# A change to a kernel

A Trainium2 kernel in Tile. Each change is traced through the code before it is run; then its result is given, and at the end why.

## The inputs

The reference program's inputs, by name, type and shape:

~~~text
x: float32 [1, 256, 256, 128]
L0_conv_mask: float32 [1, 256, 256]
L0_conv_ln_w: float32 [128]
L0_conv_ln_b: float32 [128]
L0_conv_w_tri: float32 [128, 4]
L0_conv_w_q: float32 [128, 128]
L0_conv_w_k: float32 [128, 128]
L0_conv_w_v: float32 [128, 128]
L0_conv_w_g: float32 [128, 128]
L0_conv_b_g: float32 [128]
L0_conv_w_o: float32 [128, 128]
L0_conv_b_o: float32 [128]
L1_conv_in_proj_w: float32 [512, 128]
L1_conv_conv_w: float32 [256, 1, 3, 3]
L1_conv_conv_b: float32 [256]
L1_conv_x_proj_w: float32 [4, 40, 256]
L1_conv_dt_projs_w: float32 [4, 256, 8]
L1_conv_dt_projs_b: float32 [4, 256]
L1_conv_A_logs: float32 [1024, 16]
L1_conv_Ds: float32 [1024]
L1_conv_ln_w: float32 [256]
L1_conv_ln_b: float32 [256]
L1_conv_out_proj_w: float32 [128, 256]
~~~

## The kernel

This version passes the check below. Parts that the changes do not touch are left out, as marked.

~~~python
import itertools
import math
from contextlib import ExitStack
import numpy as np
import concourse.bass as bass
import concourse.tile as tile
from concourse import mybir
from concourse.masks import make_identity
from concourse._compat import with_exitstack
F32 = mybir.dt.float32
AF = mybir.ActivationFunctionType
ALU = mybir.AluOpType
AX = mybir.AxisListType
PSUM = bass.MemoryType.PSUM
DRAM = bass.MemoryType.DRAM
P = 128
IMG = 256
NT = IMG * IMG
C = 128
NH = 4
HC = 32
DI = 256
NS = 16
DTR = 8
KD = 4
WIN = 8
BW = 64
NSEQ = BW // WIN
SEQ = 2 * WIN * WIN
# ... lines 30 to 35 stand in the diff
    def xy2d(n, x, y):
        d = 0
        s = n // 2
        while s > 0:
            rx = 1 if (x & s) > 0 else 0
            ry = 1 if (y & s) > 0 else 0
            d += s * s * ((3 * rx) ^ ry)
            if ry == 0:
                if rx == 1:
                    x = s - 1 - x
                    y = s - 1 - y
                x, y = y, x
            s //= 2
        return d
    order = np.argsort([xy2d(WIN, x, y) for y in range(WIN) for x in range(WIN)])
    first = [(int(p) // WIN, int(p) % WIN) for p in order]
    return first, [(c, r) for r, c in first]
@with_exitstack
def kernel_body(
    ctx: ExitStack,
    tc: tile.TileContext,
    x: bass.AP,
    mask: bass.AP,
    ln0_w: bass.AP,
    ln0_b: bass.AP,
    w_tri: bass.AP,
    w_q: bass.AP,
    w_k: bass.AP,
    w_v: bass.AP,
    w_g: bass.AP,
    b_g: bass.AP,
    w_o: bass.AP,
    b_o: bass.AP,
    in_proj: bass.AP,
    conv_w: bass.AP,
    conv_b: bass.AP,
    x_proj: bass.AP,
    dt_w: bass.AP,
    dt_b: bass.AP,
    a_log: bass.AP,
    d_skip: bass.AP,
    ln1_w: bass.AP,
    ln1_b: bass.AP,
    out_proj: bass.AP,
    group_mean: bass.AP,
    out: bass.AP,
):
    nc = tc.nc
    dram = ctx.enter_context(tc.tile_pool(name="dram", bufs=1, space=DRAM))
# ... lines 85 to 88 left out
    const = ctx.enter_context(tc.tile_pool(name="const", bufs=1))
    ident = const.tile([P, P], F32, name="ident")
    make_identity(nc, ident)
# ... lines 92 to 95 left out
    one = const.tile([P, 1], F32, name="one")
    nc.vector.memset(one, 1.0)
    stats = const.tile([P, NT // 512, 6], F32, name="stats")
    gn = const.tile([P, 2, 2], F32, name="gn")
    def column(pool, name, src, n=1):
        t = pool.tile([P, n], F32, name=name)
        nc.sync.dma_start(out=t, in_=src)
        return t
    def rsqrt(dst, var):
        nc.scalar.activation(dst, var, AF.Ln, bias=eps)
        nc.scalar.activation(dst, dst, AF.Exp, scale=-0.5)
    def group_norm(which):
        with tc.tile_pool(name=f"gn{which}", bufs=1) as sp, tc.tile_pool(
            name=f"gnp{which}", bufs=1, space=PSUM
        ) as pp:
            mv = sp.tile([P, 2], F32, name="mv")
            nc.vector.bn_aggr(mv, stats.rearrange("p n s -> p (n s)"))
            mg_p = pp.tile([P, 1], F32, name="mg_p")
# ... lines 114 to 127 left out
    with tc.tile_pool(name="st", bufs=3) as sp:
# ... lines 129 to 136 left out
    ga, gb = group_norm(0)
    with tc.tile_pool(name="lnc", bufs=1) as cp, tc.tile_pool(
        name="lnx", bufs=3
    ) as xp, tc.tile_pool(name="lnt", bufs=3) as tp, tc.tile_pool(
        name="lnp", bufs=2, space=PSUM
    ) as pp:
        avg = cp.tile([P, P], F32, name="avg")
        nc.vector.memset(avg, 1.0 / C)
        lw = column(cp, "lw", ln0_w)
        lb = column(cp, "lb", ln0_b)
# ... lines 147 to 150 left out
        for i in range(NT // CH):
# ... lines 152 to 155 left out
            for j in range(CH // 512):
                cols = slice(j * 512, (j + 1) * 512)
                xg = tp.tile([P, 512], F32, name="xg")
                nc.gpsimd.tensor_scalar(xg, xt[:, cols], ga, gb, ALU.mult, ALU.add)
                mean = pp.tile([P, 512], F32, name="mean")
                nc.tensor.matmul(mean, avg, xg, start=True, stop=True)
                xc = tp.tile([P, 512], F32, name="xc")
                nc.vector.tensor_sub(xc, xg, mean)
                sq = tp.tile([P, 512], F32, name="sq")
                nc.scalar.activation(sq, xc, AF.Square)
                var = pp.tile([P, 512], F32, name="var")
                nc.tensor.matmul(var, avg, sq, start=True, stop=True)
                rs = tp.tile([P, 512], F32, name="rs")
# ... lines 169 to 176 left out
    with tc.tile_pool(name="atc", bufs=1) as cp, tc.tile_pool(
        name="atx", bufs=3
    ) as xp, tc.tile_pool(name="att", bufs=2) as tp, tc.tile_pool(
        name="ats", bufs=3
    ) as wp, tc.tile_pool(name="atps", bufs=2, space=PSUM) as ps_s, tc.tile_pool(
        name="atpt", bufs=2, space=PSUM
    ) as ps_t, tc.tile_pool(name="atpm", bufs=2, space=PSUM) as ps_m:
# ... lines 184 to 188 left out
        for t, src in ((wq, w_q), (wk, w_k), (wv, w_v), (wg, w_g), (wo, w_o)):
# ... lines 190 to 200 left out
        for pr in range(IMG // 2):
# ... lines 202 to 226 left out
            g_p = ps_m.tile([P, 512], F32, name="g_p", tag="m")
            nc.tensor.matmul(g_p, wg, xn, start=True, stop=True)
            ge = tp.tile([P, 512], F32, name="ge")
            nc.scalar.activation(ge, g_p, AF.Exp, bias=nbg, scale=-1.0)
            nc.gpsimd.tensor_scalar(ge, ge, 1.0, 1.0, ALU.add, ALU.mult)
            gate = tp.tile([P, 512], F32, name="gate")
            nc.vector.reciprocal(gate, ge)
            o_p = ps_m.tile([P, 512], F32, name="o_p", tag="m")
            for r in range(2):
                row = slice(r * IMG, (r + 1) * IMG)
                for hp in range(2):
                    sc = ps_s.tile([P, 2, 2, IMG], F32, name="sc")
                    for mc in range(2):
                        m0 = r * IMG + mc * P
                        for hh in range(2):
                            base = (2 * hp + hh) * HC
                            nc.tensor.matmul(
                                sc[:, hh, mc, :],
                                qs[base : base + HC, m0 : m0 + P],
                                ks[base : base + HC, row],
# ... lines 247 to 249 left out
                    at = wp.tile([P, 4, IMG], F32, name="at")
                    nc.vector.tensor_add(
                        at,
# ... lines 253 to 255 left out
                    nc.gpsimd.tensor_add(
                        at, at, mb[:, row].unsqueeze(1).to_broadcast([P, 4, IMG])
                    )
                    nmax = wp.tile([P, 4], F32, name="nmax")
                    nc.vector.tensor_reduce(nmax, at, AX.X, ALU.max, negate=True)
                    den = wp.tile([P, 4], F32, name="den")
                    for j in range(4):
                        nc.scalar.activation(
                            at[:, j, :],
                            at[:, j, :],
                            AF.Exp,
                            bias=nmax[:, j : j + 1],
# ... lines 268 to 270 left out
                    nc.vector.reciprocal(rden, den)
                    nc.gpsimd.tensor_mul(
                        at, at, rden.unsqueeze(2).to_broadcast([P, 4, IMG])
                    )
                    for hh in range(2):
                        base = (2 * hp + hh) * HC
                        aT_p = ps_t.tile([P, 2, IMG], F32, name="aT_p")
                        for n in range(2):
                            for mc in range(2):
                                nc.tensor.transpose(
                                    aT_p[:, n, mc * P : (mc + 1) * P],
                                    at[:, 2 * hh + mc, n * P : (n + 1) * P],
                                    ident,
# ... lines 284 to 287 left out
                        else:
                            nc.scalar.copy(aT, aT_p)
                        for n in range(2):
                            nc.tensor.matmul(
                                o_p[base : base + HC, row],
                                vs[:, r, n, base : base + HC],
                                aT[:, n, :],
                                start=(n == 0),
                                stop=(n == 1),
                            )
            og = tp.tile([P, 512], F32, name="og")
            nc.vector.tensor_mul(og, o_p, gate)
            y_p = ps_m.tile([P, 512], F32, name="y_p", tag="m")
            nc.tensor.matmul(y_p, wo, og, start=True, stop=True)
            nc.vector.scalar_tensor_tensor(xr, y_p, bo, xr, ALU.add, ALU.add)
            nc.vector.bn_stats(stats[:, pr, :], xr)
# ... lines 304 to 315 stand in the diff
    nc.sync.dma_start(out=wconv, in_=conv_w.partition_broadcast(P))
# ... lines 317 to 331 stand in the diff
    lw = column(wts, "lw1", ln1_w, 2)
    lb = column(wts, "lb1", ln1_b, 2)
    bdt = column(wts, "bdt", dt_b, 2 * KD)
    am = column(wts, "am", a_log, 2 * KD * NS)
    nc.scalar.activation(am, am, AF.Exp)
    nc.vector.tensor_scalar(am, am, -1.0, None, ALU.mult)
    dsk = wts.tile([P, 2, KD], F32, name="dsk")
# ... lines 339 to 378 stand in the diff
                r_lo, r_hi = max(y0 - 1, 0), min(y0 + WIN + 1, IMG)
                t = xg[
                    :, hf, r_lo - y0 + 1 : r_hi - y0 + 1, c_lo - x0 + 1 : c_hi - x0 + 1
                ]
                nc.sync.dma_start(out=t, in_=x1_i[:, r_lo:r_hi, c_lo:c_hi])
                inner.append(t)
                if r_lo == y0:
                    nc.gpsimd.memset(xg[:, hf, 0, :], 0.0)
                if r_hi == y0 + WIN:
                    nc.gpsimd.memset(xg[:, hf, WIN + 1, :], 0.0)
                if c_lo == x0:
# ... lines 390 to 584 stand in the diff
            for _ in part:
# ... lines 586 to 642 stand in the diff
    from concourse.bass_utils import run_bass_kernel_spmd as _run
    a = {k: np.asarray(v) for k, v in inputs.items()}
    l0 = {k[8:]: v for k, v in a.items() if k.startswith("L0_conv_")}
    l1 = {k[8:]: v for k, v in a.items() if k.startswith("L1_conv_")}
    def halves(v):
        return np.moveaxis(v.reshape(*v.shape[:-1], 2, P), -1, 0)
    blocks = np.arange(P) // 4
    given = {
        "x": a["x"].reshape(NT, C).T,
        "mask": l0["mask"].reshape(1, NT),
        "ln0_w": l0["ln_w"].reshape(C, 1),
        "ln0_b": l0["ln_b"].reshape(C, 1),
        "w_tri": l0["w_tri"],
        "w_q": l0["w_q"],
        "w_k": l0["w_k"],
        "w_v": l0["w_v"],
# ... lines 659 to 663 left out
        "conv_w": l1["conv_w"].reshape(DI, 9).T,
        "conv_b": halves(l1["conv_b"]),
        "x_proj": l1["x_proj_w"].transpose(2, 0, 1),
        "dt_w": l1["dt_projs_w"].transpose(2, 0, 1),
        "dt_b": halves(l1["dt_projs_b"]).reshape(P, 2 * KD),
        "a_log": l1["A_logs"].reshape(KD, 2, P, NS).transpose(2, 0, 1, 3).reshape(P, -1),
        "d_skip": l1["Ds"].reshape(KD, 2, P).transpose(2, 1, 0),
# ... lines 671 to 677 left out
    for name, v in given.items():
        v = np.ascontiguousarray(v)
        arrays[f"in_{name}_dram"] = v
        args.append(
            nc.dram_tensor(
# ... lines 683 to 685 left out
    args.append(nc.dram_tensor("out_0_dram", (C, NT), F32, kind="ExternalOutput").ap())
# ... lines 687 to 691 left out
~~~

## The check

Each version is built for the chip and then run in the instruction-level simulator with its race detector on. The run must end, and the outputs must be finite and agree with the reference within bounds. A version can fail by a data race, a semaphore race, a deadlock, NaN or inf, wrong values, a read of memory that it has not written, or a refusal by the build. The simulator fills memory that was never written with NaN and refuses most reads of bytes that still belong to an earlier tile. Tile gives a tile its slot at its first write; tiles of one tag take their slots in the order in which the code first writes them, while other ready work may be reordered; a deadlock over slots is found when the kernel is built. The race detector takes semaphore waits and drains, with what follows from them, as order. Queue order serves between TensorE's matmuls and transposes, except in the row-tile case below; on another engine it does not order a compute instruction's write after an earlier compute instruction's read, whatever the distance. It also counts as data races, when nothing orders them, two engines on one PSUM bank and 32-partition quadrant, reads included; two matmuls from different row tiles of one tiling mode into one bank and quadrant; and two Pool instructions in which different Q7 cores both read or both write the same 16 partitions, the cores being counted from each operand's start partition. A wait on an engine's compute instruction covers its earlier compute instructions. Most reads of SBUF or PSUM bytes last written under another tensor's name are refused, padding included.

## Change 1, to the kernel above

~~~diff
--- before.py
+++ after.py
@@ -30,6 +30,8 @@
 GS = 4
 GT = GS * SEQ
 NQ = 4
+NBLK = 4
+FLOOR = -40.0
 EPS = 1e-5
 INF = 1e9
 def hilbert_positions():
@@ -304,12 +306,6 @@
             nc.sync.dma_start(out=x1_d[:, toks], in_=xr)
     ga, gb = group_norm(1)
     wts = ctx.enter_context(tc.tile_pool(name="wts", bufs=1))
-    avg = wts.tile([P, P], F32, name="avg1")
-    nc.vector.memset(avg, 1.0 / DI)
-    sel = wts.tile([P, NS, P], F32, name="sel")
-    nc.vector.tensor_copy(
-        sel, ident[:, DTR : DTR + NS].unsqueeze(2).to_broadcast([P, NS, P])
-    )
     win = wts.tile([P, 2 * DI], F32, name="win")
     nc.sync.dma_start(out=win, in_=in_proj)
     wconv = wts.tile([P, 9, DI], F32, name="wconv")
@@ -317,15 +313,25 @@
     nc.vector.tensor_mul(
         wconv, wconv, win[:, 0:DI].unsqueeze(1).to_broadcast([P, 9, DI])
     )
-    wx = wts.tile([P, 2, KD, P], F32, name="wx")
+    wx = wts.tile([P, 2, 2, P], F32, name="wx")
     nc.vector.memset(wx, 0.0)
     for dh in range(2):
+        for k in range(KD):
+            o, back = k % 2, k // 2
+            for at, lo, n in (
+                (32 * back, 0, DTR),
+                (64 + NS * back, DTR, NS),
+                (96 + NS * back, DTR + NS, NS),
+            ):
+                nc.sync.dma_start(
+                    out=wx[:, dh, o, at : at + n],
+                    in_=x_proj[dh * P : (dh + 1) * P, k, lo : lo + n],
+                )
+    wdt = wts.tile([P, 2, DI], F32, name="wdt")
+    for back in range(2):
         nc.sync.dma_start(
-            out=wx[:, dh, :, 0 : DTR + 2 * NS], in_=x_proj[dh * P : (dh + 1) * P]
+            out=wdt[32 * back : 32 * back + DTR], in_=dt_w[:, 2 * back : 2 * back + 2]
         )
-    wdt = wts.tile([P, KD, DI], F32, name="wdt")
-    nc.vector.memset(wdt, 0.0)
-    nc.sync.dma_start(out=wdt[0:DTR], in_=dt_w)
     wout = wts.tile([P, 2, C], F32, name="wout")
     nc.sync.dma_start(out=wout, in_=out_proj.rearrange("(h p) c -> p h c", p=P))
     cb = column(wts, "cb", conv_b, 2)
@@ -339,40 +345,67 @@
     nc.sync.dma_start(out=dsk, in_=d_skip)
     dsum = wts.tile([P, 2], F32, name="dsum")
     nc.vector.tensor_reduce(dsum, dsk, AX.X, ALU.add)
-    orders = hilbert_positions()
-    step_of = [{pos: s for s, pos in enumerate(o)} for o in orders]
-    xp = ctx.enter_context(tc.tile_pool(name="bx", bufs=2))
-    bp = ctx.enter_context(tc.tile_pool(name="bb", bufs=1))
-    gp = ctx.enter_context(tc.tile_pool(name="gg", bufs=2))
-    qp = ctx.enter_context(tc.tile_pool(name="qq", bufs=2))
+    dskip = wts.tile([P, 2, P], F32, name="dskip")
+    for dh in range(2):
+        nc.vector.tensor_scalar(dskip[:, dh], ident, dsum[:, dh : dh + 1], None, ALU.mult)
+    perm = wts.tile([P, 2, P], F32, name="perm")
+    permt = wts.tile([P, 2, P], F32, name="permt")
+    halves_of = ident.rearrange("p (f w) -> p f w", f=2)
+    for o, positions in enumerate(hilbert_positions()):
+        for s, (wy, wx_) in enumerate(positions):
+            nc.vector.tensor_copy(
+                perm[:, o, 2 * s : 2 * s + 2], halves_of[:, :, wy * WIN + wx_]
+            )
+    with tc.tile_pool(name="pmp", bufs=1, space=PSUM) as pp:
+        pt_p = pp.tile([P, 2, P], F32, name="pt_p")
+        for o in range(2):
+            nc.tensor.transpose(pt_p[:, o], perm[:, o], ident)
+        nc.vector.tensor_copy(permt, pt_p)
+    zpool = ctx.enter_context(tc.tile_pool(name="zd", bufs=1, space=DRAM))
+    bdiag = [
+        [
+            zpool.tile([NBLK, P, 64, 8], F32, name=f"z{k}{nh}")
+            for nh in range(2)
+        ]
+        for k in range(KD)
+    ]
+    with tc.tile_pool(name="zz", bufs=1) as sp:
+        zero = sp.tile([P, 512], F32, name="zero")
+        nc.vector.memset(zero, 0.0)
+        for k in range(KD):
+            for nh in range(2):
+                for blk in range(NBLK):
+                    nc.sync.dma_start(
+                        out=bdiag[k][nh][blk].rearrange("p t n -> p (t n)"), in_=zero
+                    )
+    one_p = ctx.enter_context(tc.tile_pool(name="one", bufs=1))
+    two_p = ctx.enter_context(tc.tile_pool(name="two", bufs=2))
+    thr_p = ctx.enter_context(tc.tile_pool(name="thr", bufs=3))
+    for_p = ctx.enter_context(tc.tile_pool(name="for", bufs=4))
     cdr = ctx.enter_context(tc.tile_pool(name="cd", bufs=3, space=DRAM))
+    ps_x = ctx.enter_context(tc.tile_pool(name="psx", bufs=2, space=PSUM))
     ps_y = ctx.enter_context(tc.tile_pool(name="psy", bufs=1, space=PSUM))
-    ps_b = ctx.enter_context(tc.tile_pool(name="psb", bufs=3, space=PSUM))
-    ps_m = ctx.enter_context(tc.tile_pool(name="psm", bufs=2, space=PSUM))
-    ps_f = ctx.enter_context(tc.tile_pool(name="psf", bufs=1, space=PSUM))
+    ps_a = ctx.enter_context(tc.tile_pool(name="psa", bufs=1, space=PSUM))
+    ps_b = ctx.enter_context(tc.tile_pool(name="psb", bufs=1, space=PSUM))
     x1_i = x1_d.rearrange("c (y x) -> c y x", x=IMG)
     out_i = out.rearrange("c (y x) -> c y x", x=IMG)
-    def fill_psum(name):
-        return ps_f.tile([P, WIN, BW], F32, name=name, tag="f")
-    def silu(dst, src, bias=0.0):
-        nc.scalar.activation(dst, src, AF.Identity, bias=bias)
-        e = gp.tile([P, WIN, BW], F32, name="e")
-        nc.scalar.activation(e, dst, AF.Exp, scale=-1.0)
-        nc.gpsimd.tensor_scalar(e, e, 1.0, 1.0, ALU.add, ALU.mult)
-        yield
-        nc.vector.reciprocal(e, e)
-        nc.gpsimd.tensor_mul(dst, dst, e)
-        yield
+    da_tiles = [one_p.tile([P, GS, NQ, SEQ], F32, name=f"da{i}") for i in range(3)]
+    da_edge = [None] * 3
+    def side(name):
+        return ps_a.tile([P, 512], F32, name=name, tag="a")
+    def fill(name):
+        return ps_b.tile([P, 512], F32, name=name, tag="b")
     class Band:
         def __init__(self, index):
             wr, cb_ = divmod(index, IMG // BW)
             self.x0 = cb_ * BW
             self.y0 = [hf * (IMG // 2) + wr * WIN for hf in range(2)]
-            self.xs = [None, None]
-            self.ysb = [None, None]
+            self.xct = [None, None]
+            self.gated = None
+            self.ysb = {}
         def load(self):
             x0 = self.x0
-            self.xg = xg = xp.tile([P, 2, WIN + 2, BW + 2], F32, name="xg")
+            self.xg = xg = two_p.tile([P, 2, WIN + 2, BW + 2], F32, name="xg")
             c_lo, c_hi = max(x0 - 1, 0), min(x0 + BW + 1, IMG)
             inner = []
             for hf, y0 in enumerate(self.y0):
@@ -390,195 +423,428 @@
                     nc.gpsimd.memset(xg[:, hf, :, 0:1], 0.0)
                 if c_hi == x0 + BW:
                     nc.gpsimd.memset(xg[:, hf, :, BW + 1 : BW + 2], 0.0)
-            yield
+            for _ in range(4):
+                yield
             for t in inner:
-                nc.gpsimd.tensor_scalar(t, t, ga, gb, ALU.mult, ALU.add)
+                nc.scalar.activation(t, t, AF.Identity, bias=gb, scale=ga)
                 yield
         def conv(self):
-            self.xc = xp.tile([P, 2, 2, WIN, BW], F32, name="xc")
-            for hf in range(2):
-                for dh in range(2):
-                    cv_p = fill_psum("cv_p")
+            self.xc = two_p.tile([P, 2, NSEQ, 2, WIN * WIN], F32, name="xc")
+            for dh in range(2):
+                for hf in range(2):
+                    cv_p = fill("cv_p")
                     for tap in range(9):
                         dy, dx = divmod(tap, 3)
                         nc.tensor.matmul(
                             cv_p,
                             wconv[:, tap, dh * P : (dh + 1) * P],
-                            self.xg[:, hf, dy : dy + WIN, dx : dx + BW],
+                            self.xg[:, hf, dy : dy + WIN, dx : dx + BW].rearrange(
+                                "p y (s x) -> p s y x", x=WIN
+                            ),
                             start=(tap == 0),
                             stop=(tap == 8),
                         )
-                    yield from silu(self.xc[:, dh, hf], cv_p, cb[:, dh : dh + 1])
-        def order(self, o):
-            self.xs[o] = xs = bp.tile([P, 2, NSEQ, SEQ], F32, name=f"xs{o}")
-            for s, (wy, wx_) in enumerate(orders[o]):
-                nc.gpsimd.tensor_copy(
-                    xs[:, :, :, 2 * s : 2 * s + 2],
-                    self.xc[:, :, :, wy, wx_::WIN].rearrange("p d f w -> p d w f"),
+                        yield
+                    b = cb[:, dh : dh + 1]
+                    e = two_p.tile([P, 512], F32, name="e")
+                    nc.vector.tensor_scalar(e, cv_p, b, FLOOR, ALU.add, ALU.max)
+                    yield
+                    logistic(e)
+                    yield
+                    nc.vector.scalar_tensor_tensor(
+                        self.xc[:, dh, :, hf, :],
+                        cv_p.rearrange("p (s w) -> p s w", s=NSEQ),
+                        b,
+                        e.rearrange("p (s w) -> p s w", s=NSEQ),
+                        ALU.add,
+                        ALU.mult,
+                    )
+                    yield
+        def turn(self):
+            for g in range(NSEQ // GS):
+                self.xct[g] = two_p.tile([P, GS, DI], F32, name="xct")
+                for s2 in range(GS // 2):
+                    t_p = fill("t_p")
+                    for j in range(2):
+                        for dh in range(2):
+                            nc.tensor.transpose(
+                                t_p[:, j * DI + dh * P : j * DI + (dh + 1) * P],
+                                self.xc[:, dh, g * GS + 2 * s2 + j].rearrange(
+                                    "p f w -> p (f w)"
+                                ),
+                                ident,
+                            )
+                    yield
+                    nc.scalar.copy(
+                        self.xct[g][:, 2 * s2 : 2 * s2 + 2].rearrange("p s d -> p (s d)"),
+                        t_p,
+                    )
+                    yield
+        def finish(self, g):
+            if self.gated is None:
+                self.gated = one_p.tile([P, 2, NSEQ, SEQ], F32, name="gated")
+            ysb = [self.ysb[g, o] for o in range(2)]
+            for s2 in range(GS // 2):
+                pair = [g * GS + 2 * s2 + j for j in range(2)]
+                y_p = fill("y_p1")
+                for j, s in enumerate(pair):
+                    yj = y_p[:, j * DI : (j + 1) * DI]
+                    for o in range(2):
+                        nc.tensor.matmul(
+                            yj,
+                            permt[:, o],
+                            ysb[o][:, 2 * s2 + j],
+                            start=(o == 0),
+                            stop=False,
+                            skip_group_check=True,
+                        )
+                    for dh in range(2):
+                        nc.tensor.matmul(
+                            yj[:, dh * P : (dh + 1) * P],
+                            self.xc[:, dh, s].rearrange("p f w -> p (f w)"),
+                            dskip[:, dh],
+                            start=False,
+                            stop=(dh == 1),
+                            skip_group_check=True,
+                        )
+                    yield
+                st = two_p.tile([P, 2, 6], F32, name="st")
+                mv = two_p.tile([P, 2, 2], F32, name="mv")
+                for j in range(2):
+                    nc.vector.bn_stats(st[:, j], y_p[:, j * DI : (j + 1) * DI])
+                for j in range(2):
+                    nc.vector.bn_aggr(mv[:, j], st[:, j])
+                yield
+                rs = two_p.tile([P, 2], F32, name="rs")
+                rsqrt(rs, mv[:, :, 1])
+                nb = two_p.tile([P, 2], F32, name="nb")
+                nc.vector.scalar_tensor_tensor(
+                    nb, mv[:, :, 0], -1.0, rs, ALU.mult, ALU.mult
                 )
-                if s % 8 == 7:
-                    yield
-        def unorder(self):
-            self.y = y = bp.tile([P, 2, 2, WIN, BW], F32, name="y")
-            for wy in range(WIN):
-                for wx_ in range(WIN):
-                    a, b = (
-                        self.ysb[o][:, :, :, 2 * s : 2 * s + 2].rearrange(
-                            "p d w f -> p d f w"
+                yield
+                yn = one_p.tile([P, 2, DI], F32, name="yn")
+                for j in range(2):
+                    nc.scalar.activation(
+                        yn[:, j],
+                        y_p[:, j * DI : (j + 1) * DI],
+                        AF.Identity,
+                        bias=nb[:, j : j + 1],
+                        scale=rs[:, j : j + 1],
+                    )
+                yield
+                w_p = fill("w_p")
+                for dh in range(2):
+                    for j in range(2):
+                        nc.tensor.transpose(
+                            w_p[:, dh * DI + j * P : dh * DI + (j + 1) * P],
+                            yn[:, j, dh * P : (dh + 1) * P],
+                            ident,
                         )
-                        for o in range(2)
-                        for s in (step_of[o][(wy, wx_)],)
-                    )
-                    nc.gpsimd.tensor_add(y[:, :, :, wy, wx_::WIN], a, b)
-                yield
-        def gates(self):
-            self.sz = sz = bp.tile([P, 2, 2, WIN, BW], F32, name="sz")
-            for hf in range(2):
+                yield
+                w = one_p.tile([P, 2, DI], F32, name="w")
                 for dh in range(2):
-                    z_p = fill_psum("z_p")
+                    nc.scalar.activation(
+                        w[:, dh],
+                        w_p[:, dh * DI : (dh + 1) * DI],
+                        AF.Identity,
+                        bias=lb[:, dh : dh + 1],
+                        scale=lw[:, dh : dh + 1],
+                    )
+                yield
+                z_p = fill("z_p")
+                for dh in range(2):
+                    for j, s in enumerate(pair):
+                        nc.tensor.matmul(
+                            z_p[:, dh * DI + j * P : dh * DI + (j + 1) * P],
+                            win[:, DI + dh * P : DI + (dh + 1) * P],
+                            self.xg[
+                                :, :, 1 : 1 + WIN, 1 + s * WIN : 1 + (s + 1) * WIN
+                            ],
+                            start=True,
+                            stop=True,
+                        )
+                yield
+                e = two_p.tile([P, 512], F32, name="e")
+                nc.vector.tensor_scalar(e, z_p, FLOOR, None, ALU.max)
+                yield
+                logistic(e)
+                yield
+                nc.vector.tensor_mul(e, e, z_p)
+                nc.vector.tensor_mul(
+                    self.gated[:, :, pair[0] : pair[0] + 2].rearrange(
+                        "p d s l -> p d (s l)"
+                    ),
+                    w,
+                    e.rearrange("p (d l) -> p d l", d=2),
+                )
+                yield
+        def store(self):
+            cols = slice(self.x0, self.x0 + BW)
+            res = one_p.tile([P, 2, WIN, BW], F32, name="res")
+            for hf, y0 in enumerate(self.y0):
+                nc.sync.dma_start(out=res[:, hf], in_=x1_i[:, y0 : y0 + WIN, cols])
+            for hf, y0 in enumerate(self.y0):
+                o_p = fill("o_p1")
+                for dh in range(2):
                     nc.tensor.matmul(
-                        z_p,
-                        win[:, DI + dh * P : DI + (dh + 1) * P],
-                        self.xg[:, hf, 1 : 1 + WIN, 1 : 1 + BW],
+                        o_p,
+                        wout[:, dh, :],
+                        self.gated[:, dh]
+                        .rearrange("p s (f y x) -> p f y s x", f=2, y=WIN)[:, hf],
+                        start=(dh == 0),
+                        stop=(dh == 1),
+                    )
+                yield
+                rf = res[:, hf].rearrange("p y x -> p (y x)")
+                nc.vector.tensor_add(rf, rf, o_p)
+                yield
+                nc.sync.dma_start(out=out_i[:, y0 : y0 + WIN, cols], in_=res[:, hf])
+    def logistic(e):
+        nc.scalar.activation(e, e, AF.Exp, scale=-1.0)
+        nc.scalar.activation(e, e, AF.Ln, bias=one)
+        nc.scalar.activation(e, e, AF.Exp, scale=-1.0)
+    def token_blocks(t):
+        return t.rearrange("c (p h s t) -> c p h s t", p=2, h=2, s=2)
+    class Job:
+        def __init__(self, band, g, o):
+            self.band, self.g, self.o = band, g, o
+            self.dt = [[None] * 2, [None] * 2]
+            self.du = [[None] * 2, [None] * 2]
+            self.dut = [None, None]
+            self.diag = {}
+            self.cc = {}
+        def u_mm(self, dh):
+            self.u_p = side("u_p")
+            u_v = token_blocks(self.u_p)
+            for s in range(GS):
+                nc.tensor.matmul(
+                    u_v[:, s // 2, :, s % 2],
+                    self.band.xct[self.g][:, s, dh * P : (dh + 1) * P],
+                    perm[:, self.o],
+                    start=True,
+                    stop=True,
+                )
+        def u_ev(self, dh):
+            if dh == 0:
+                self.u = one_p.tile([P, 2, GT], F32, name="u")
+            nc.scalar.copy(self.u[:, dh], self.u_p)
+        def xd_mm(self):
+            self.xd_p = side("xd_p")
+            for dh in range(2):
+                nc.tensor.matmul(
+                    self.xd_p,
+                    wx[:, dh, self.o],
+                    self.u[:, dh],
+                    start=(dh == 0),
+                    stop=(dh == 1),
+                )
+        def xd_ev(self):
+            self.xd = one_p.tile([P, GT], F32, name="xd")
+            nc.scalar.copy(self.xd, self.xd_p)
+        def bt_mm(self):
+            self.c_d = cdr.tile([2 * NS, GT], F32, name="c_d")
+            c_v = self.c_d.rearrange("c (p s h t) -> c p h s t", p=2, s=2, h=2)
+            x_v = token_blocks(self.xd[96:128])
+            for p in range(2):
+                nc.sync.dma_start(out=c_v[:, p], in_=x_v[:, p])
+            self.bt_p = side("bt_p")
+            for i in range(NBLK):
+                nc.tensor.transpose(
+                    self.bt_p[:, i * 32 : (i + 1) * 32],
+                    self.xd[64:96, i * P : (i + 1) * P],
+                    ident[64:96, 64:96],
+                )
+        def bt_ev(self):
+            self.bt = two_p.tile([P, NBLK, 2, NS], F32, name="bt")
+            nc.scalar.copy(
+                self.bt.rearrange("p b k n -> p (b k n)"), self.bt_p[:, 0 : NBLK * 32]
+            )
+        def spread(self):
+            for back in range(2):
+                for nh in range(2):
+                    z = bdiag[self.o + 2 * back][nh]
+                    for s in range(2):
+                        base = z[0, 64 * s]
+                        nc.sync.dma_start(
+                            out=bass.AP(
+                                tensor=base.tensor,
+                                offset=base.offset,
+                                ap=[[520, 64], [P * 512, NBLK], [1, 8]],
+                            ),
+                            in_=self.bt[
+                                64 * s : 64 * s + 64, :, back, nh * 8 : nh * 8 + 8
+                            ],
+                        )
+        def diag_load(self, back, nh):
+            t = two_p.tile([P, NBLK, 64, 8], F32, name="diag")
+            nc.sync.dma_start(
+                out=t, in_=bdiag[self.o + 2 * back][nh].rearrange("b p t n -> p b t n")
+            )
+            self.diag[back, nh] = t
+        def cc_load(self, back, q):
+            t = thr_p.tile([P, NQ, GS, SEQ], F32, name="cc")
+            r = back * NS + q * NQ
+            nc.sync.dma_start(
+                out=t.rearrange("p n s t -> p n (s t)"),
+                in_=self.c_d[r : r + NQ].partition_broadcast(P),
+            )
+            self.cc[back, q] = t
+        def dt_mm(self, back, dh):
+            self.dt_p = side("dt_p")
+            rows = slice(32 * back, 32 * back + DTR)
+            dt_v = self.dt_p.rearrange("c (p s h t) -> c p h s t", p=2, s=2, h=2)
+            x_v = token_blocks(self.xd[rows])
+            for p in range(2):
+                nc.tensor.matmul(
+                    dt_v[:, p],
+                    wdt[rows, self.o, dh * P : (dh + 1) * P],
+                    x_v[:, p],
+                    start=True,
+                    stop=True,
+                )
+        def dt_act(self, back, dh):
+            k = self.o + 2 * back
+            b = bdt[:, 2 * k + dh : 2 * k + dh + 1]
+            self.sp = sp = one_p.tile([P, GT], F32, name="sp")
+            nc.scalar.activation(sp, self.dt_p, AF.Abs, bias=b)
+            nc.scalar.activation(sp, sp, AF.Exp, scale=-1.0)
+            nc.scalar.activation(sp, sp, AF.Ln, bias=one)
+            dt = two_p.tile([P, GT], F32, name=f"dt{dh}")
+            nc.scalar.activation(dt, self.dt_p, AF.Relu, bias=b)
+            self.dt[back][dh] = dt
+        def dt_add(self, back, dh):
+            dt = self.dt[back][dh]
+            nc.gpsimd.tensor_add(dt, dt, self.sp)
+        def du_mul(self, back, dh):
+            du = two_p.tile([P, GT], F32, name=f"du{dh}", bufs=1)
+            nc.gpsimd.tensor_mul(
+                token_blocks(du),
+                self.dt[back][dh].rearrange("c (p s h t) -> c p h s t", p=2, s=2, h=2),
+                token_blocks(self.u[:, dh]),
+            )
+            self.du[back][dh] = du
+        def dut_mm(self, back, p):
+            self.dut_p = side("dut_p")
+            for dh in range(2):
+                for h in range(2):
+                    nc.tensor.transpose(
+                        self.dut_p[:, h * DI + dh * P : h * DI + (dh + 1) * P],
+                        self.du[back][dh][:, (2 * p + h) * P : (2 * p + h + 1) * P],
+                        ident,
+                    )
+        def dut_ev(self, back, p):
+            if p == 0:
+                self.dut[back] = two_p.tile([P, 2, 2, DI], F32, name="dut")
+            nc.scalar.copy(
+                self.dut[back][:, p].rearrange("p h d -> p (h d)"), self.dut_p
+            )
+        def script(self, nxt):
+            return {
+                0: [lambda: self.dt_mm(1, 0), lambda: self.diag_load(0, 1)],
+                1: [lambda: self.dt_act(1, 0)],
+                2: [lambda: self.dt_add(1, 0)],
+                3: [lambda: self.dt_mm(1, 1), lambda: self.du_mul(1, 0)],
+                4: [lambda: self.dt_act(1, 1)],
+                5: [lambda: self.dt_add(1, 1)],
+                6: [lambda: self.du_mul(1, 1)],
+                8: [lambda: self.dut_mm(1, 0), lambda: self.diag_load(1, 0)],
+                9: [lambda: self.dut_ev(1, 0)],
+                10: [lambda: self.dut_mm(1, 1)],
+                11: [lambda: self.dut_ev(1, 1)],
+                16: [lambda: self.diag_load(1, 1)],
+            } | (nxt.own_script() if nxt else {})
+        def own_script(self):
+            return {
+                12: [lambda: self.u_mm(0)],
+                13: [lambda: self.u_ev(0)],
+                14: [lambda: self.u_mm(1)],
+                15: [lambda: self.u_ev(1)],
+                17: [lambda: self.xd_mm()],
+                18: [lambda: self.xd_ev()],
+                19: [lambda: self.bt_mm()],
+                20: [lambda: self.bt_ev(), lambda: self.dt_mm(0, 0)],
+                21: [lambda: self.spread(), lambda: self.dt_act(0, 0)],
+                22: [lambda: self.dt_add(0, 0)],
+                23: [lambda: self.dt_mm(0, 1), lambda: self.du_mul(0, 0)],
+                24: [lambda: self.dt_act(0, 1), lambda: self.diag_load(0, 0)],
+                25: [lambda: self.dt_add(0, 1)],
+                26: [lambda: self.du_mul(0, 1)],
+                27: [lambda: self.dut_mm(0, 0)],
+                28: [lambda: self.dut_ev(0, 0)],
+                29: [lambda: self.dut_mm(0, 1)],
+                30: [lambda: self.dut_ev(0, 1)],
+            }
+    class Unit:
+        def __init__(self, job, back, q, dh, p):
+            self.job, self.back, self.q, self.dh, self.p = job, back, q, dh, p
+        def decay(self, index, half):
+            job, back = self.job, self.back
+            da, k = da_tiles[index % 3], job.o + 2 * back
+            lo, hi, edge = (0, SEQ - 1, SEQ - 1) if back else (1, SEQ, 0)
+            if da_edge[index % 3] != edge:
+                da_edge[index % 3] = edge
+                nc.gpsimd.memset(da[:, :, :, edge], 0.0)
+            dt = job.dt[back][self.dh].rearrange("p (s t) -> p s t", s=GS)
+            for j in (2 * half, 2 * half + 1):
+                a0 = (2 * k + self.dh) * NS + self.q * NQ + j
+                nc.scalar.activation(
+                    da[:, :, j, lo:hi], dt[:, :, lo:hi], AF.Exp, scale=am[:, a0 : a0 + 1]
+                )
+        def input(self):
+            job, p = self.job, self.p
+            diag = job.diag[self.back, self.q // 2]
+            n0 = self.q % 2 * NQ
+            self.b_p = b_p = ps_x.tile([P, 2, NQ, SEQ], F32, name="b_p")
+            for h in range(2):
+                for s in range(2):
+                    rows = slice(64 * s, 64 * s + 64)
+                    nc.tensor.matmul(
+                        b_p[:, s, :, h * 64 : (h + 1) * 64],
+                        job.dut[self.back][rows, p, h, self.dh * P : (self.dh + 1) * P],
+                        diag[rows, 2 * p + h, :, n0 : n0 + NQ].rearrange(
+                            "p t n -> p n t"
+                        ),
                         start=True,
                         stop=True,
                     )
-                    yield from silu(sz[:, dh, hf], z_p)
-        def finish(self):
-            for hf, y0 in enumerate(self.y0):
-                cols = slice(self.x0, self.x0 + BW)
-                res = xp.tile([P, WIN, BW], F32, name="res", bufs=1)
-                nc.sync.dma_start(out=res, in_=x1_i[:, y0 : y0 + WIN, cols])
-                y = [self.y[:, dh, hf] for dh in range(2)]
-                yf = [t.rearrange("p y x -> p (y x)") for t in y]
-                for dh in range(2):
-                    nc.vector.scalar_tensor_tensor(
-                        yf[dh],
-                        self.xc[:, dh, hf].rearrange("p y x -> p (y x)"),
-                        dsum[:, dh : dh + 1],
-                        yf[dh],
-                        ALU.mult,
-                        ALU.add,
-                    )
-                mean = fill_psum("mean1").rearrange("p y x -> p (y x)")
-                for dh in range(2):
-                    nc.tensor.matmul(mean, avg, yf[dh], start=(dh == 0), stop=(dh == 1))
-                yield
-                for dh in range(2):
-                    nc.vector.tensor_sub(yf[dh], yf[dh], mean)
-                yield
-                var = fill_psum("var1").rearrange("p y x -> p (y x)")
-                for dh in range(2):
-                    sq = gp.tile([P, 512], F32, name="sq1", bufs=1)
-                    nc.scalar.activation(sq, yf[dh], AF.Square)
-                    nc.tensor.matmul(var, avg, sq, start=(dh == 0), stop=(dh == 1))
-                rs = gp.tile([P, 512], F32, name="rs1", bufs=1)
-                rsqrt(rs, var)
-                yield
-                for dh in range(2):
-                    nc.vector.scalar_tensor_tensor(
-                        yf[dh], yf[dh], lw[:, dh : dh + 1], rs, ALU.mult, ALU.mult
-                    )
-                for dh in range(2):
-                    nc.vector.scalar_tensor_tensor(
-                        yf[dh],
-                        yf[dh],
-                        lb[:, dh : dh + 1],
-                        self.sz[:, dh, hf].rearrange("p y x -> p (y x)"),
-                        ALU.add,
-                        ALU.mult,
-                    )
-                o_p = fill_psum("o_p1")
-                for dh in range(2):
+        def scan(self, index):
+            self.h = h = for_p.tile([P, 2, NQ, SEQ], F32, name="h")
+            da = da_tiles[index % 3][:, 2 * self.p : 2 * self.p + 2]
+            out_, d0, d1 = (
+                t.rearrange("p s n t -> p (s n t)") for t in (h, da, self.b_p)
+            )
+            if self.back:
+                out_, d0, d1 = out_[:, ::-1], d0[:, ::-1], d1[:, ::-1]
+            nc.vector.tensor_tensor_scan(
+                out=out_, data0=d0, data1=d1, initial=0.0, op0=ALU.mult, op1=ALU.add
+            )
+        def weigh(self):
+            cc = self.job.cc[self.back, self.q][:, :, 2 * self.p : 2 * self.p + 2]
+            nc.gpsimd.tensor_mul(self.h, self.h, cc.rearrange("p n s t -> p s n t"))
+        def reduce(self):
+            job, p = self.job, self.p
+            first = self.back == 0 and self.q == 0 and self.dh == 0
+            if first and p == 0:
+                job.y_p = ps_y.tile([P, GS, DI], F32, name="y_p")
+            last = self.back == 1 and self.q == NS // NQ - 1 and self.dh == 1
+            for s in range(2):
+                for j in range(NQ):
                     nc.tensor.matmul(
-                        o_p, wout[:, dh, :], y[dh], start=(dh == 0), stop=(dh == 1)
-                    )
-                yield
-                nc.vector.tensor_add(res, res, o_p)
-                nc.sync.dma_start(out=out_i[:, y0 : y0 + WIN, cols], in_=res)
-                yield
-    class Step:
-        def __init__(self, band, o, g, back):
-            self.band, self.o, self.back = band, o, back
-            self.seqs = slice(g * GS, (g + 1) * GS)
-            self.k = o + 2 * back
-        def prepare(self):
-            k = self.k
-            u = [
-                self.band.xs[self.o][:, dh, self.seqs, :].rearrange("p w l -> p (w l)")
-                for dh in range(2)
-            ]
-            xd_p = ps_m.tile([P, GT], F32, name="xd_p", tag="m")
-            for dh in range(2):
-                nc.tensor.matmul(
-                    xd_p, wx[:, dh, k, :], u[dh], start=(dh == 0), stop=(dh == 1)
-                )
-            self.xd = xd = gp.tile([P, GT], F32, name="xd")
-            nc.scalar.copy(xd, xd_p)
-            self.c_d = cdr.tile([NS, GT], F32, name="c_d")
-            nc.sync.dma_start(out=self.c_d, in_=xd[DTR + NS : DTR + 2 * NS, :])
-            self.dt, self.du = [], []
-            for dh in range(2):
-                dt_p = ps_m.tile([P, GT], F32, name="dt_p", tag="m")
-                nc.tensor.matmul(
-                    dt_p, wdt[:, k, dh * P : (dh + 1) * P], xd, start=True, stop=True
-                )
-                b = bdt[:, 2 * k + dh : 2 * k + dh + 1]
-                sp = gp.tile([P, GT], F32, name="sp", bufs=1)
-                nc.scalar.activation(sp, dt_p, AF.Abs, bias=b)
-                dt = gp.tile([P, GT], F32, name=f"dt{dh}")
-                nc.scalar.activation(dt, dt_p, AF.Relu, bias=b)
-                nc.scalar.activation(sp, sp, AF.Exp, scale=-1.0)
-                nc.scalar.activation(sp, sp, AF.Ln, bias=one)
-                nc.gpsimd.tensor_add(dt, dt, sp)
-                du = gp.tile([P, GT], F32, name=f"du{dh}")
-                nc.gpsimd.tensor_mul(du, dt, u[dh])
-                self.dt.append(dt)
-                self.du.append(du)
-        def operands(self, q):
-            self.cc = qp.tile([P, NQ, GT], F32, name="cc")
-            nc.sync.dma_start(
-                out=self.cc,
-                in_=self.c_d[q * NQ : (q + 1) * NQ, :].partition_broadcast(P),
-            )
-            self.bb = qp.tile([P, NQ, GT], F32, name="bb")
-            for j in range(NQ):
-                b_p = ps_b.tile([P, GT], F32, name="b_p")
-                nc.tensor.matmul(
-                    b_p, sel[:, q * NQ + j, :], self.xd, start=True, stop=True
-                )
-                nc.scalar.copy(self.bb[:, j, :], b_p)
-        def scan(self, q, dh, y_p):
-            k, back = self.k, self.back
-            da = qp.tile([P, NQ, GT], F32, name="da")
-            for j in range(NQ):
-                a0 = (2 * k + dh) * NS + q * NQ + j
-                nc.scalar.activation(
-                    da[:, j, :], self.dt[dh], AF.Exp, scale=am[:, a0 : a0 + 1]
-                )
-            first = SEQ - 1 if back else 0
-            nc.gpsimd.memset(
-                da.rearrange("p n (w l) -> p n w l", l=SEQ)[:, :, :, first], 0.0
-            )
-            h = qp.tile([P, NQ, GT], F32, name="h")
-            nc.vector.tensor_mul(
-                h, self.bb, self.du[dh].unsqueeze(1).to_broadcast([P, NQ, GT])
-            )
-            hf, daf = (t.rearrange("p n t -> p (n t)") for t in (h, da))
-            if back:
-                hf, daf = hf[:, ::-1], daf[:, ::-1]
-            nc.vector.tensor_tensor_scan(
-                out=hf, data0=daf, data1=hf, initial=0.0, op0=ALU.mult, op1=ALU.add
-            )
-            nc.vector.tensor_mul(h, h, self.cc)
-            for j in range(NQ):
-                n = q * NQ + j
-                nc.tensor.matmul(
-                    y_p,
-                    ident,
-                    h[:, j, :],
-                    start=(back == 0 and n == 0),
-                    stop=(back == 1 and n == NS - 1),
+                        job.y_p[:, 2 * p + s, self.dh * P : (self.dh + 1) * P],
+                        self.h[:, s, j],
+                        ident,
+                        start=(first and s == 0 and j == 0),
+                        stop=(last and s == 1 and j == NQ - 1),
+                        is_transpose=True,
+                        skip_group_check=True,
+                    )
+            if last:
+                if p == 0:
+                    job.ysb = two_p.tile([P, GS, DI], F32, name=f"ysb{job.o}", bufs=1)
+                    job.band.ysb[job.g, job.o] = job.ysb
+                nc.scalar.copy(
+                    job.ysb[:, 2 * p : 2 * p + 2].rearrange("p s d -> p (s d)"),
+                    job.y_p[:, 2 * p : 2 * p + 2].rearrange("p s d -> p (s d)"),
                 )
     def run(*parts):
         for part in parts:
@@ -586,57 +852,73 @@
                 pass
     n_bands = IMG // 2 // WIN * (IMG // BW)
     bands = [Band(i) for i in range(n_bands)]
-    run(bands[0].load(), bands[0].conv(), bands[0].order(0))
-    steps = [
-        Step(b, o, g, back)
-        for b in bands
-        for o in range(2)
-        for g in range(NSEQ // GS)
+    jobs = [Job(b, g, o) for b in bands for g in range(NSEQ // GS) for o in range(2)]
+    units = [
+        Unit(job, back, q, dh, p)
+        for job in jobs
         for back in range(2)
+        for q in range(NS // NQ)
+        for dh in range(2)
+        for p in range(2)
     ]
-    steps[0].prepare()
-    per_band = 2 * (NSEQ // GS) * 2
-    fillers = []
-    for i, step in enumerate(steps):
-        band = step.band
-        b, at_step = divmod(i, per_band)
-        if at_step == 0:
-            run(*(f for _, f in fillers))
-            fillers = [(16, band.order(1))]
-            if b:
-                prev = bands[b - 1]
-                fillers.append(
-                    (0, itertools.chain(prev.unorder(), prev.gates(), prev.finish()))
-                )
-            if b + 1 < n_bands:
-                nxt = bands[b + 1]
-                fillers.append((29, nxt.load()))
-                fillers.append((33, itertools.chain(nxt.conv(), nxt.order(0))))
-        if step.back == 0:
-            y_p = [
-                ps_y.tile([P, GT], F32, name=f"y_p{dh}", tag=f"y{dh}")
-                for dh in range(2)
-            ]
-            if step.seqs.start == 0:
-                band.ysb[step.o] = bp.tile([P, 2, NSEQ, SEQ], F32, name=f"ysb{step.o}")
-        for q in range(NS // NQ):
-            step.operands(q)
-            for dh in range(2):
-                step.scan(q, dh, y_p[dh])
-                place = (at_step * (NS // NQ) + q) * 2 + dh
-                for start, filler in fillers:
-                    if place >= start:
-                        next(filler, None)
-            if q == 1 and i + 1 < len(steps):
-                steps[i + 1].prepare()
-        if step.back == 1:
-            for dh in range(2):
-                nc.scalar.copy(
-                    band.ysb[step.o][:, dh, step.seqs, :].rearrange("p w l -> p (w l)"),
-                    y_p[dh],
-                )
-    run(*(f for _, f in fillers))
-    run(bands[-1].unorder(), bands[-1].gates(), bands[-1].finish())
+    quads = [(job, back, q) for job in jobs for back in range(2) for q in range(NS // NQ)]
+    per_job = 32
+    per_band = per_job * 2 * (NSEQ // GS)
+    with tc.manual_schedule():
+        run(bands[0].load(), bands[0].conv(), bands[0].turn())
+        for _, calls in sorted(jobs[0].own_script().items()):
+            for call in calls:
+                call()
+        for c in range(2):
+            job, back, q = quads[c]
+            job.cc_load(back, q)
+        for half in range(4):
+            units[half].decay(half // 2, half % 2)
+        units[0].input()
+        script, filler = {}, iter(())
+        for i, unit in enumerate(units):
+            j, place = divmod(i, per_job)
+            b, at = divmod(i, per_band)
+            if place == 0:
+                script = jobs[j].script(jobs[j + 1] if j + 1 < len(jobs) else None)
+            if at == 0:
+                run(filler)
+                parts = []
+                if b:
+                    parts += [(6, bands[b - 1].finish(1)), (6, bands[b - 1].store())]
+                if b + 1 < n_bands:
+                    nxt = bands[b + 1]
+                    parts += [(6, nxt.load()), (6, nxt.conv()), (6, nxt.turn())]
+                parts.append((per_band // 2 + 6, bands[b].finish(0)))
+                def filling(parts=parts):
+                    for start, part in parts:
+                        while (yield) < start:
+                            pass
+                        for _ in part:
+                            yield
+                filler = filling()
+                next(filler)
+            if i + 4 < len(units):
+                units[i + 4].decay(i // 2 + 2, i % 2)
+            if i + 1 < len(units):
+                units[i + 1].input()
+            unit.scan(i // 2)
+            unit.weigh()
+            if i >= 2:
+                units[i - 2].reduce()
+            for call in script.get(place, ()):
+                call()
+            c = i // 4
+            if i % 4 == 0 and c + 2 < len(quads):
+                job, back, q = quads[c + 2]
+                job.cc_load(back, q)
+            try:
+                filler.send(at)
+            except StopIteration:
+                pass
+        for unit in units[-2:]:
+            unit.reduce()
+        run(bands[-1].finish(1), bands[-1].store())
 def kernel(**inputs):
     import concourse.bacc as _bacc
     import concourse.tile as _tile
~~~

### Trace

1. Hunks in order.
- Constants `NBLK`, `FLOOR`.
- `avg1` and `sel` removed; `wx` packed as [P,2,2,P]; `wdt` [P,2,DI] with rows 0:8 and 32:40 filled.
- New `dskip`, `perm`, `permt`; eight DRAM tensors `z{k}{nh}`, zero-filled.
- New pools: `one` (1), `two` (2), `thr` (3), `for` (4), PSUM `psx` (2), `psa` (1); `psy` stays at 1 and `psb` goes from 3 to 1.
- `Band` rewritten: `load`, `conv`, `turn`, `finish(g)`, `store`. Tags include `xg`, `xc`, `xct`, `e`, `gated`, `res`.
- `Job` and `Unit` replace `Step`, with tags `diag`, `cc`, `dt*`, `du*`, `dut`, `ysb*`, `h`, `b_p`, `y_p`.
- The main loop runs under `tc.manual_schedule()`, with scripts by place and fillers by `at`.

2. Space. `b_p` holds 2*4*128*4 = 4096 B, two banks, times 2 bufs = 4. `y_p` takes 2, `psa` 1, `psb` 1: 8 banks exactly.
SBUF: `one` 49152 B, `two` about 85.3 KB, `thr` 24576, `for` 16384, `wts` about 20.1 KB, visible `const` about 3.7 KB. The sum is near 199 KB in decimal bytes against about 212,800, so there is room.

3. Are unwritten rows of `wdt` read? `dt_mm` uses `rows = slice(32 * back, 32 * back + DTR)`, which is 0:8 or 32:40. Both are filled by `out=wdt[32 * back : 32 * back + DTR]`. `wx` is memset before its DMAs. Both close.

4. Does `spread` land on the diagonal? A row of `z` is 512 elements, so step 520 moves one row and one t. `[P * 512, NBLK]` steps blocks. The base row is 64*s, the last row 64*s+63, in bounds. The rest is zero from the fill. `diag_load` later reads the same tensor. Its contents match `dut`, whose partitions are s*64+t in block 2p+h.

5. Do row tiles share a bank in `input`? Rows 0:64 write `b_p[:, 0]` (bank 0) and rows 64:128 write `b_p[:, 1]` (bank 1). Each bank sees one row tile, so this closes. `dt_mm` switches rows 0 and 32 only across tiles of `side`, with ScalarE readers between.

6. Do the accumulation bits hold? `y_p[:, 2p:2p+2]` is 2048 B, one bank per p. `start=(first and s == 0 and j == 0)` clears it once; later columns find clear bits and overwrite, then add. In `finish`, the j=1 start clears bits of j=0 only after that half is complete. The arithmetic fits the Trainium skill's PSUM page: a clear removes bits, not data.

7. Rotation of `cc`: at i=4c, quad c+2 takes the slot of c-1, whose last `weigh` is at i=4c-1. `diag`: load (1,0) at place 8 takes the slot of (0,0), last read by `input` of unit 7 at i=6; load (1,1) at 16 follows the last read of (0,1) at i=14. Both tags rotate in time.

8. Rotation of `xct` (2 bufs) depends on filler timing. Each send advances one yield, and each end of a part costs one more send. In band 0 the parts are load, conv, turn, then `finish(0)`.
- `load`: 4 + 2 = 6 yields. `send(6)` enters, so at = 6..11; at 12 it ends.
- `conv`: 4 pairs, each 9 tap yields plus 3, so 48; at = 13..60; 61 ends.
- `turn`: 8 yields at 62..69. Copies into band 1 `xct[0]` come at 63 and 65. Transposes for g=1 come at 66, and the first write of band 1 `xct[1]` is `nc.scalar.copy` at 67.

9. Is band 0 `xct[1]` finished by 67? Its readers are `u_mm` of jobs 2 and 3, with `self.band.xct[self.g]`. Job 2 (g=1, o=0) has them at places 12 and 14 of job 0+1, i=44 and 46. Job 3 (g=1, o=1) has them at places 12 and 14 of job 2: i=64+12=76 and 78. The last read is therefore coded at 78, eleven iterations after the new write.

10. Could another slot serve at 67? The order of first writes is b0g0, b0g1, b1g0, b1g1. b1g0 takes the slot of b0g0 at 63 (last read i=14). b1g1 needs that of b0g1, and there are only two. So the ScalarE copy at 67 must follow the matmuls at 78.
Those matmuls need earlier ScalarE work: `u_mm(1)` writes the single `side` bank after `u_ev(0)`, a `nc.scalar.copy` at 77. ScalarE is a strict FIFO in the Trainium skill's TensorE page, so 77 stands behind 67. Copy 67 waits for matmul 78, matmul 78 waits for copy 77, and copy 77 waits behind 67. That is a cycle.

11. Could reordering break it? Outside `manual_schedule` the blocked copy might be passed by ready work. Here the whole loop stands in `with tc.manual_schedule():`, whose name says the written order is kept. Its exact behaviour is not printed, so some doubt stays.

12. Other single-buffer tags: `ysb0` with `bufs=1`. In band 0, `finish(0)` starts at 71 and reads the second pair at 82 and 83; the next `ysb0` write is `reduce` of unit 94 at i=96. That is in time.
For bands ≥ 1 the fillers run `finish(1)` (22 yields, 6..27), `store` 29..32, load 34..39, conv 41..88, turn 90..97, `finish(0)` 99..120. The write of the new `ysb0` at 96 precedes reads of the old one at 99 and 110. ScalarE holds at 96, while the filler bank still needs the `turn` copy at 97. This is a second cycle of the same kind.

13. `xg` and `xc`: band 2's load and conv in band 1 begin at 34 and 41, after `finish(1)` of band 0 ended at 28. Those close.

14. Engine legality. The scan has one PSUM input, and `tensor_mul(e, e, z_p)` has one. GpSimd operands are all SBUF. `du_mul` carries four free dims; the Trainium skill's 4-D layout does not settle how many that instruction takes, so a small build risk remains.

15. Weighing. The arithmetic and bank layout hold. The slot cycle on `xct` in band 0 holds in the written order, and the one on `ysb0` in band 1 follows it. The build is expected to find no free slot for band 1 `xct[1]` and report a deadlock. The chief doubt is whether the manual order lets blocked work be passed.

Verdict before the run: it deadlocks (chance of passing: 14 in 100).

### Result

The version deadlocked.

~~~text
DeadlockException: Deadlock detected!
Tile xct_28068 (needed by I-28097, InstTensorCopy from kernel.py::478) is waiting for a slot of tag 'xct' (without tag= or offset=, a tile's tag is its name) of pool 'two' (bufs=2); all of that tag's slots are held by xct_26383, xct_27964.
Tile diag_28216 (needed by I-28217, InstDMACopy from kernel.py::680) is waiting for a slot of tag 'diag' (without tag= or offset=, a tile's tag is its name) of pool 'two' (bufs=2); all of that tag's slots are held by diag_27824, diag_28013.
Tile t_p_28124 (needed by I-28125, InstMatmult from kernel.py::470) is waiting for a slot of tag 'b' of pool 'psb' (bufs=1); all of that tag's slots are held by t_p_28069.
If the tiles on a line above must be live at the same time, raise bufs= for their tag or give some of them another tag.
  line 969, in kernel: with _tile.TileContext(nc) as tc:
~~~

## Trying a fix

Steps 8 to 10 found it: `xct_28068` is band 1's `xct[1]`, first written at 67; the two holders are band 0's `xct[1]` and band 1's `xct[0]`. Waiting `diag` and `t_p` follow. Step 12's `ysb0` is the same slip; its bands need a second slot.

~~~diff
--- before.py
+++ after.py
@@ -841,5 +841,7 @@
             if last:
                 if p == 0:
-                    job.ysb = two_p.tile([P, GS, DI], F32, name=f"ysb{job.o}", bufs=1)
+                    job.ysb = two_p.tile(
+                        [P, GS, DI], F32, name=f"ysb{job.o}", bufs=2 - job.o
+                    )
                     job.band.ysb[job.g, job.o] = job.ysb
                 nc.scalar.copy(
@@ -889,5 +891,5 @@
                 if b + 1 < n_bands:
                     nxt = bands[b + 1]
-                    parts += [(6, nxt.load()), (6, nxt.conv()), (6, nxt.turn())]
+                    parts += [(6, nxt.load()), (6, nxt.conv()), (80, nxt.turn())]
                 parts.append((per_band // 2 + 6, bands[b].finish(0)))
                 def filling(parts=parts):
~~~

Band 0's `turn` copies fall at 81, 83, 85 and 87, after the reads at 78 and before band 1's first use at 108. `finish(0)` then reads `ysb0` until 101, in later bands until 111; its second slot covers the write at 96. That slot adds 4096 bytes, near 204,000 of about 212,800. Later bands keep `turn` at 90. What remains is a fault hidden behind the deadlock, such as the four free dimensions in `du_mul`. Chance of passing: 73 in 100.

The patched version was refused by the build.

~~~text
ValueError: Unable to balance aps with more than 3 dims for APs c_d_26414 and xd_26412 with shapes [32, 2, 2, 64] and [32, 4, 1, 64]; aps [[512, 32], [64, 2], [128, 2], [1, 64]] and [[512, 32], [64, 4], [1, 1], [1, 64]]
  Generated at kernel.py:649
  line 971, in kernel: with _tile.TileContext(nc) as tc:
~~~

### A second try, on top of the first

The deadlock is gone: scheduling now passes `xct_28068`, and a fault in job 0's instructions, which the deadlock hid, shows. `c_d_26414` and `xd_26412` are the two sides of the `bt_mm` DMA. For one `p`, `c_v[:, p]` has steps 64 over `h` and 128 over `s`, while `x_v[:, p]` runs on without a gap as four pieces of 64. With rows and `t`, the first side keeps four dims; the balance allows three. The change set this off by permuting `h` and `s` inside one DMA. Fixing `h` as well leaves rows, `s` and `t`. The other new DMAs count three dims or fewer. `du_mul` has the same shape of excess: `dt` keeps four unmergeable free dims, so it is split over `p`, as `dt_mm` is.

~~~diff
--- before.py
+++ after.py
@@ -647,5 +647,6 @@
             x_v = token_blocks(self.xd[96:128])
             for p in range(2):
-                nc.sync.dma_start(out=c_v[:, p], in_=x_v[:, p])
+                for h in range(2):
+                    nc.sync.dma_start(out=c_v[:, p, h], in_=x_v[:, p, h])
             self.bt_p = side("bt_p")
             for i in range(NBLK):
@@ -718,9 +719,11 @@
         def du_mul(self, back, dh):
             du = two_p.tile([P, GT], F32, name=f"du{dh}", bufs=1)
-            nc.gpsimd.tensor_mul(
-                token_blocks(du),
-                self.dt[back][dh].rearrange("c (p s h t) -> c p h s t", p=2, s=2, h=2),
-                token_blocks(self.u[:, dh]),
-            )
+            dt_v = self.dt[back][dh].rearrange("c (p s h t) -> c p h s t", p=2, s=2, h=2)
+            for p in range(2):
+                nc.gpsimd.tensor_mul(
+                    token_blocks(du)[:, p],
+                    dt_v[:, p],
+                    token_blocks(self.u[:, dh])[:, p],
+                )
             self.du[back][dh] = du
         def dut_mm(self, back, p):
~~~

Each DMA now has steps 512, 128 and 1 on the `c_d` side, against 512 and a run of 128 elements in `xd`, so three dims suffice. Four DMAs write disjoint columns and cover all 512. The two products in `du_mul` also write disjoint halves on the same partitions, and no tile or slot is added. The remaining risk is a fault that only the simulator can show, in the accumulating transposes or the small row tiles. Chance of passing: 70 in 100.

The patched version passed the check.

The run confirms that both refusals are gone; it was in the simulator, not on a chip. The patch cures the slot cycle and the refused DMA. It gives up band 0's early `turn`, 4096 bytes and one undivided product in `du_mul`. The second `ysb0` slot and the `du_mul` split are not proven, since no run tested either alone. "Later bands keep `turn` at 90" is false for the last band, which has no `turn`. So is "in later bands until 111": the last band's `finish(0)` reads `ysb0` at 70, 71, 81 and 82.

## Why change 1 failed

The deciding rule is in the first message: a first write waits while all slots of its tag are held. That ready work did not pass the blocked copy follows from `tc.manual_schedule()` together with that result.

Before the change there was no `xct`, and the loop stood outside a manual schedule.

The second rule is also a message's: a DMA whose two sides cannot be matched in three dims is refused. The earlier code copied rows of `xd` to `c_d` unpermuted.

On a chip. The build stops while the instructions are being ordered, so no program exists and nothing reaches a chip.

The trace in hindsight. The verdict was right. Steps 8 to 10 decided it. Step 10's ring through `u_ev(0)` stands; a shorter one runs through `t_p`, whose next transposes at 68 wait for the stuck copy and stand ahead of `u_mm` on TensorE.

Step 12, "For bands ≥ 1": the last of 64 bands has no load, conv or turn, so its `finish(0)` starts at 70 and its `ysb0` cycle is absent.

No run showed the `ysb0` cycle; the patched version excludes it with a second slot. The first result settles step 11's guess about `manual_schedule`. Step 14 looked at engine operands only and missed the four dims in the `bt_mm` DMA; its doubt about `du_mul` stays open, because the patched version splits that product untested.

To carry over. When generator fillers are interleaved by hand under a manual schedule, count their yields to find the iteration of each first write, and check that the last reader of the slot it takes is coded earlier, or can run without any work that stands behind that write. Recount for the first band, a middle band and the last, since their filler lists differ. Then count the dims of each permuted DMA after merging.
